# A change to a kernel

A Trainium2 kernel in Tile. Each change is traced through the code before it is run; then its result is given, and at the end why.

## The inputs

The reference program's inputs, by name, type and shape:

~~~text
L0_attn_x: float32 [8, 1024, 256]
L0_attn_w_qkv: float32 [768, 256]
L0_attn_w_proj: float32 [256, 256]
L0_attn_b_proj: float32 [256]
L0_ffn_gate_w: float32 [16, 256]
L0_ffn_gate_b: float32 [16]
L0_ffn_We1: float32 [16, 256, 128]
L0_ffn_be1: float32 [16, 128]
L0_ffn_We2: float32 [16, 128, 256]
L0_ffn_be2: float32 [16, 256]
L0_ffn_We3: float32 [16, 256, 128]
L0_ffn_be3: float32 [16, 128]
L0_ffn_ws1: float32 [256, 256]
L0_ffn_bs1: float32 [256]
L0_ffn_ws2: float32 [256, 256]
L0_ffn_bs2: float32 [256]
L0_ffn_ws3: float32 [256, 256]
L0_ffn_bs3: float32 [256]
~~~

## The kernel

This version passes the check below. Parts that the changes do not touch are left out, as marked.

~~~python
from contextlib import ExitStack
from functools import partial
import concourse.bass as bass
import concourse.tile as tile
from concourse import mybir
from concourse.ap import dram_disjoint_views
from concourse.masks import make_identity
from concourse._compat import with_exitstack
F32 = mybir.dt.float32
I32 = mybir.dt.int32
BF16 = mybir.dt.bfloat16
U32 = mybir.dt.uint32
AF = mybir.ActivationFunctionType
ALU = mybir.AluOpType
AX = mybir.AxisListType
PSUM = bass.MemoryType.PSUM
P = 128
BIG = 3.0e38
LN_EPS = 1e-5
ATTN_EPS = 1.1920928955078125e-07
@with_exitstack
def macaron_kernel(
# ... lines 23 to 39 left out
):
    nc = tc.nc
    B, N, D = x.shape
    E = wexp.shape[1]
    WROW = wexp.shape[2]
    HD = 16
    H = D // HD
    NT = N // P
    NC = D // P
    NS = ws1.shape[1] // P
    TB = 512
    TPB = TB // P
    NB = N // TB
    NG = 4
    EPG = E // NG
    T = B * N
    K = 2
    RB = 256
    NR = RB // P
    CAP = T + P
    DR = D + 8
    SKIP = 1 << 24
    HT = TPB
    VL = 8
    N1 = ((T - N) * K - E * (RB - 1)) // RB // VL * VL
    N2 = -(-((K * T - E) // P + E - NR * N1) // VL) * VL
    NBLK = N1 + N2 // NR
    NBH = -(-max(N1, N2 + 1) // VL) * VL
    MB = T // P
    USUAL = (K * T) // RB + E // NR // 2 + 1
    GC = P // HT
    const = ctx.enter_context(tc.tile_pool(name="const", bufs=1))
    wp = ctx.enter_context(tc.tile_pool(name="weights", bufs=1))
    xpool = ctx.enter_context(tc.tile_pool(name="xres", bufs=4))
    big = ctx.enter_context(tc.tile_pool(name="big", bufs=3))
    mid = ctx.enter_context(tc.tile_pool(name="mid", bufs=3))
    rp = ctx.enter_context(tc.tile_pool(name="route", bufs=1))
    ps_h = ctx.enter_context(tc.tile_pool(name="ps_h", bufs=2, space=PSUM))
    ps_y = ctx.enter_context(tc.tile_pool(name="ps_y", bufs=2, space=PSUM))
    ps_m = ctx.enter_context(tc.tile_pool(name="ps_m", bufs=2, space=PSUM))
# ... lines 80 to 88 left out
    def load_x(b, src, pieces=1):
        xt = xpool.tile([P, NT, D], F32, tag="x", name=f"x_{b}")
        n = NT // pieces
        for i in range(pieces):
            nc.sync.dma_start(
                out=xt[:, i * n : (i + 1) * n, :], in_=src[:, i * n : (i + 1) * n, :]
            )
        return xt
    xs = {0: load_x(0, x_v[0], 4)}
    ws1_sb = wp.tile([P, NC, NS * P], F32, name="ws1_sb")
    ws3_sb = wp.tile([P, NC, NS * P], F32, name="ws3_sb")
    ws2_sb = wp.tile([P, NS, D], F32, name="ws2_sb")
    nc.sync.dma_start(out=ws1_sb[:], in_=ws1.rearrange("(c p) i -> p c i", p=P))
    nc.sync.dma_start(out=ws3_sb[:], in_=ws3.rearrange("(c p) i -> p c i", p=P))
    gwT = wp.tile([P, NC, GC], F32, name="gwT")
    nc.vector.memset(gwT[:], 0.0)
    nc.sync.dma_start(out=gwT[:, :, 0:E], in_=gate_wT.rearrange("(c p) e -> p c e", p=P))
    bc = const.tile([P, 2 * NS], F32, name="bc")
# ... lines 107 to 109 left out
    gb = const.tile([P, E], F32, name="gb")
    nc.sync.dma_start(out=gb[:], in_=gate_b.partition_broadcast(P))
    hb2 = const.tile([P, D], F32, name="hb2")
    nc.sync.dma_start(out=hb2[:], in_=bs2.partition_broadcast(P))
    nc.vector.tensor_scalar(hb2[:], hb2[:], 0.5, None, ALU.mult)
    bpj = const.tile([P, D], F32, name="bpj")
    nc.sync.dma_start(out=bpj[:], in_=b_proj.partition_broadcast(P))
    wall = wp.tile([P, E, WROW], F32, name="wall")
    wqk_sb = wp.tile([P, NC, 2 * D], F32, name="wqk_sb")
    wv_sb = wp.tile([P, NC, D], F32, name="wv_sb")
    wproj_sb = wp.tile([P, NC, D], F32, name="wproj_sb")
    HALF = TPB * D
    E_KEPT = E - -(-8 * HALF // WROW)
    def lent(i, name):
        o = E_KEPT * WROW + i * HALF
        return wall.rearrange("p e w -> p (e w)")[:, o : o + HALF]
    def load_experts(lo):
        for g in range(4):
            es = slice(lo + g * (E - lo) // 4, lo + (g + 1) * (E - lo) // 4)
            nc.sync.dma_start(out=wall[:, es, :], in_=wexp[:, es, :])
    def load_late_weights():
        load_experts(0)
        nc.sync.dma_start(out=wqk_sb[:], in_=w_qkT.rearrange("(c p) f -> p c f", p=P))
        nc.sync.dma_start(out=wv_sb[:], in_=w_v.rearrange("(c p) f -> p c f", p=P))
        nc.sync.dma_start(out=wproj_sb[:], in_=w_projT.rearrange("(c p) f -> p c f", p=P))
    ident = const.tile([P, P], F32, name="ident")
    make_identity(nc, ident[:])
    eps_ln = const.tile([P, 1], F32, name="eps_ln")
    nc.gpsimd.memset(eps_ln[:], LN_EPS)
    early = rp.tile([P, 1], F32, tag="rstd", name="early", bufs=2)
    nc.scalar.activation(early[:], eps_ln[:], AF.Sqrt)
    def ramp(n, first, step, name):
        t = const.tile([P, n], F32, name=name)
        nc.gpsimd.iota(
            t[:], pattern=[[step, n]], base=first, channel_multiplier=0,
            allow_small_or_imprecise_dtypes=True,
        )
        return t
    rev = ramp(E, E, -1, "rev")
    eoff = ramp(E, 0, CAP, "eoff")
    iblk = ramp(NBH, 0, 1, "iblk")
    gm1 = ramp(NG, -1, 1, "gm1")
    before = const.tile([P, NG, NG], F32, name="before")
    nc.gpsimd.memset(before[:], 1.0)
    nc.gpsimd.affine_select(
        out=before[:], in_=before[:], pattern=[[-1, NG], [1, NG]],
        compare_op=ALU.is_gt, fill=0.0, base=0, channel_multiplier=0,
    )
    headmask = const.tile([P, P // HD, HD], F32, name="headmask")
    nc.gpsimd.memset(headmask[:], 1.0)
    nc.gpsimd.affine_select(
        out=headmask[:], in_=headmask[:], pattern=[[-HD, P // HD], [0, HD]],
        compare_op=ALU.is_ge, fill=0.0, base=0, channel_multiplier=1,
    )
    nc.gpsimd.affine_select(
        out=headmask[:], in_=headmask[:], pattern=[[HD, P // HD], [0, HD]],
        compare_op=ALU.is_ge, fill=0.0, base=HD - 1, channel_multiplier=-1,
    )
    mask2d = headmask.rearrange("p h d -> p (h d)")
    ones = const.tile([P, P], F32, name="ones")
    nc.gpsimd.memset(ones[:], 1.0)
    ones_c = const.tile([P, P], BF16, name="ones_c")
    nc.gpsimd.memset(ones_c[:], 1.0)
    nlow = const.tile([P, P], BF16, name="nlow")
    nc.gpsimd.memset(nlow[:], -1.0)
    nc.gpsimd.affine_select(
        out=nlow[:], in_=nlow[:], pattern=[[-1, P]], compare_op=ALU.is_ge, fill=0.0,
        base=0, channel_multiplier=1,
    )
    scanm = const.tile([P, E, NT], BF16, name="scanm")
    nc.gpsimd.memset(scanm[:], 1.0)
    nc.gpsimd.memset(scanm[:, :, 0:1], 0.0)
    NXT, NXT_KEPT = 6, 2
    shared_room = {}
    def room(name):
        if "pool" in shared_room:
            shared_room.pop("ctx").close()
        shared_room["ctx"] = ExitStack()
        shared_room["pool"] = shared_room["ctx"].enter_context(
            tc.tile_pool(name=name, bufs=1, reuse_waits="tile")
        )
        shared_room["turn"] = 0
    def half(tag, shape, name, dtype=F32):
        if tag == "xnT":
            n = shared_room["turn"] % NXT
            shared_room["turn"] += 1
            if n < NXT - NXT_KEPT:
                return shared_room["pool"].tile(
                    shape, dtype, tag=tag, name=name, bufs=NXT - NXT_KEPT
                )
            return big.tile(shape, dtype, tag=tag, name=name, bufs=NXT_KEPT)
        return big.tile(shape, dtype, tag=tag, name=name, bufs={"xn": 8, "k": 2}[tag])
    def biases(which):
        room(f"biases{which}")
        b2 = shared_room["pool"].tile([P, E, D], F32, tag="b2", name=f"b2_{which}", bufs=1)
        for g in range(4):
            es = slice(g * E // 4, (g + 1) * E // 4)
            nc.sync.dma_start(out=b2[:, es, :], in_=be2[es, :].partition_broadcast(P))
        shared_room["turn"] = NXT - NXT_KEPT
        return b2
    room("rows0")
    ctx.callback(lambda: shared_room["ctx"].close())
    shared_room["turn"] = (NXT - NXT_KEPT - (B - 1) * NB) % NXT
    def layernorm(xt, name, res, width, parts=1):
        n = NT // parts
        for part in range(parts):
            mv = rp.tile([P, n, 2], F32, tag="mv", name=f"mv_{name}_{part}", bufs=2)
            for t in range(n):
                st = rp.tile([P, 6], F32, tag="st", name=f"st_{name}_{part}_{t}", bufs=4)
                nc.vector.bn_stats(out=st[:], in_=xt[:, part * n + t, :])
                nc.vector.bn_aggr(out=mv[:, t, :], in_=st[:])
                if t % 2:
                    yield
            rstd = rp.tile([P, n], F32, tag="rstd", name=f"rstd_{name}_{part}", bufs=2)
            nc.scalar.activation(rstd[:], mv[:, :, 1], AF.Sqrt, bias=eps_ln[:])
            nc.vector.reciprocal(rstd[:], rstd[:])
            nmr = rp.tile([P, n], F32, tag="nmr", name=f"nmr_{name}_{part}", bufs=2)
            nc.vector.scalar_tensor_tensor(
                nmr[:], mv[:, :, 0], -1.0, rstd[:], ALU.mult, ALU.mult
            )
            for i in range(n):
                h, t = divmod(part * n + i, HT)
                if t == 0:
                    res.append(half("xn", [P, HT, width], f"xn_{name}_{h}"))
                    if width == D + 1:
                        nc.gpsimd.memset(res[h][:, :, D : D + 1], 1.0)
                nc.scalar.activation(
                    res[h][:, t, 0:D], xt[:, part * n + i, :], AF.Identity,
# ... lines 238 to 241 left out
    def transposed(xns, name, res, places=None):
        for nb, xn in enumerate(xns):
            xnT = places[nb] if places else half("xnT", [P, NC, TB], f"xnT_{name}_{nb}")
            for c in range(NC):
                pt = ps_m.tile([P, TPB, P], F32, tag="m", name=f"pt_{name}_{nb}_{c}")
                for t in range(TPB):
                    nc.tensor.transpose(
                        pt[:, t, :], xn[:, t, c * P : (c + 1) * P], ident[:]
                    )
                nc.scalar.copy(xnT[:, c, :], pt.rearrange("p t n -> p (t n)"))
            res.append(xnT)
            yield
    def tile_of(halves, c, j):
        return halves[j // HT][:, c, (j % HT) * P : (j % HT + 1) * P]
    def pick_first_max(vals, n, name, oh):
        mx = rp.tile([P, NT], F32, tag="mx", name=f"mx_{name}")
        nc.vector.tensor_reduce(mx[:], vals, axis=AX.X, op=ALU.max)
        nc.vector.tensor_tensor(
            oh, vals, mx[:].unsqueeze(2).to_broadcast([P, NT, n]), ALU.is_equal
        )
        nc.vector.tensor_tensor(
            oh, oh, rev[:, E - n : E].unsqueeze(1).to_broadcast([P, NT, n]), ALU.mult
        )
        nc.vector.tensor_reduce(mx[:], oh, axis=AX.X, op=ALU.max)
        nc.vector.tensor_tensor(
            oh, oh, mx[:].unsqueeze(2).to_broadcast([P, NT, n]), ALU.is_equal
        )
    def layernorm_both(xt, name, res):
        for h in range(NB):
            res.append(half("xn", [P, HT, DR], f"xn_{name}_{h}"))
        tiles = [(xt[:, j, :], res[j // HT][:, j % HT, 0:D]) for j in range(NT)]
        mv = rp.tile([P, HT, 2], F32, tag="mv", name=f"mv_{name}", bufs=2)
        sums = rp.tile([P, HT, 2], F32, tag="mv", name=f"sums_{name}", bufs=2)
        rstd = rp.tile([P, NT], F32, tag="rstd", name=f"rstd_{name}", bufs=2)
        nmr = rp.tile([P, NT], F32, tag="nmr", name=f"nmr_{name}", bufs=2)
        one, two = slice(0, HT), slice(HT, NT)
        for t in range(HT):
            st = rp.tile([P, 6], F32, tag="st", name=f"st_{name}_{t}", bufs=4)
            nc.vector.bn_stats(out=st[:], in_=tiles[t][0])
            nc.vector.bn_aggr(out=mv[:, t, :], in_=st[:])
            x_, xn = tiles[HT + t]
            nc.scalar.activation(xn, x_, AF.Identity, accum_out=sums[:, t, 0:1])
            if t % 2:
                yield
        nc.vector.tensor_scalar(nmr[:, two], sums[:, :, 0], -1.0 / D, None, ALU.mult)
        for t in range(HT):
            x_, xn = tiles[HT + t]
            nc.scalar.activation(
                xn, x_, AF.Square, bias=nmr[:, HT + t : HT + t + 1],
                accum_out=sums[:, t, 1:2],
            )
# ... lines 293 to 298 left out
        nc.vector.reciprocal(rstd[:], rstd[:])
        nc.vector.scalar_tensor_tensor(
            nmr[:, one], mv[:, :, 0], -1.0, rstd[:, one], ALU.mult, ALU.mult
        )
        nc.vector.tensor_tensor(nmr[:, two], nmr[:, two], rstd[:, two], ALU.mult)
        for j, (x_, xn) in enumerate(tiles):
            nc.scalar.activation(
                xn, x_, AF.Identity, bias=nmr[:, j : j + 1], scale=rstd[:, j : j + 1]
            )
            if j % HT == HT - 1:
                yield
    def new_base(which):
        base = rp.tile([P, E], F32, tag="base", name=f"base_{which}", bufs=2)
        nc.gpsimd.tensor_copy(base[:], eoff[:])
        return base
    def route(base, which, b, xns, xnT, fine=False):
        name = f"{which}_{b}"
        pgT = ps_m.tile([P, NB, P], F32, tag="m", name=f"pgT_{name}")
        for nb in range(NB):
            for c in range(NC):
                for t in range(HT):
                    g = slice(t * GC, (t + 1) * GC)
                    nc.tensor.matmul(
                        pgT[g, nb, :], gwT[:, c, :], xnT[nb][:, c, t * P : (t + 1) * P],
                        start=(c == 0), stop=(c == NC - 1), tile_position=(0, t * GC),
                    )
        gT = mid.tile([P, NB, P], F32, tag="hb", name=f"gT_{name}", bufs=3)
        nc.scalar.copy(gT[:], pgT[:])
        yield
        pgs = ps_m.tile([P, NT, GC], F32, tag="m", name=f"pg_{name}")
        for nb in range(NB):
# ... lines 330 to 334 left out
        sm = rp.tile([P, NT], F32, tag="sm", name=f"sm_{name}")
        pr = rp.tile([P, NT, E], F32, tag="pr", name=f"pr_{name}")
        nc.vector.tensor_reduce(sm[:], pg, axis=AX.X, op=ALU.max)
        nc.vector.tensor_tensor(
            pr[:], pg, sm[:].unsqueeze(2).to_broadcast([P, NT, E]), ALU.subtract
        )
        nc.scalar.activation(pr[:], pr[:], AF.Exp)
        nc.vector.tensor_reduce(sm[:], pr[:], axis=AX.X, op=ALU.add)
        nc.vector.reciprocal(sm[:], sm[:])
        nc.vector.tensor_tensor(
            pr[:], pr[:], sm[:].unsqueeze(2).to_broadcast([P, NT, E]), ALU.mult
        )
        yield
        sc = rp.tile([P, NT, E], F32, tag="sc", name=f"sc_{name}")
        nc.vector.tensor_tensor(
            sc[:], pr[:], gb[:].unsqueeze(1).to_broadcast([P, NT, E]), ALU.add
        )
        pairs = sc.rearrange("p j (q two) -> p (j q) two", two=2)
        npair = NT * E // 2
        hi = rp.tile([P, npair], F32, tag="hi", name=f"hi_{name}")
        lo = rp.tile([P, npair], F32, tag="lo", name=f"lo_{name}")
        nc.vector.tensor_tensor(hi[:], pairs[:, :, 0], pairs[:, :, 1], ALU.max)
        nc.vector.tensor_tensor(lo[:], pairs[:, :, 0], pairs[:, :, 1], ALU.min)
        hv = hi.rearrange("p (g two) -> p g two", two=2)
        lv = lo.rearrange("p (g two) -> p g two", two=2)
        gs = rp.tile([P, NT, NG], F32, tag="gs", name=f"gs_{name}")
        g2 = rp.tile([P, NT * NG], F32, tag="g2", name=f"g2_{name}")
        l2 = rp.tile([P, NT * NG], F32, tag="l2", name=f"l2_{name}")
        gsv = gs.rearrange("p j g -> p (j g)")
        nc.vector.tensor_tensor(l2[:], lv[:, :, 0], lv[:, :, 1], ALU.max)
        nc.vector.tensor_tensor(g2[:], hv[:, :, 0], hv[:, :, 1], ALU.min)
        nc.vector.tensor_tensor(g2[:], g2[:], l2[:], ALU.max)
        nc.vector.tensor_tensor(gsv, hv[:, :, 0], hv[:, :, 1], ALU.max)
        nc.vector.tensor_tensor(gsv, gsv, g2[:], ALU.add)
        yield
        cg = rp.tile([P, NT, NG, NG], F32, tag="cum", name=f"cg_{name}")
        nc.vector.tensor_tensor(
            cg[:], gs[:].unsqueeze(3).to_broadcast([P, NT, NG, NG]),
            gs[:].unsqueeze(2).to_broadcast([P, NT, NG, NG]), ALU.is_ge,
        )
        nc.vector.tensor_tensor(
            cg[:], cg[:], before[:].unsqueeze(1).to_broadcast([P, NT, NG, NG]), ALU.mult
        )
        won = rp.tile([P, NT, NG], F32, tag="won", name=f"won_{name}")
        lost = rp.tile([P, NT, NG], F32, tag="lost", name=f"lost_{name}")
        nc.vector.tensor_reduce(lost[:], cg.rearrange("p j a g -> p j g a"), axis=AX.X, op=ALU.add)
        nc.vector.tensor_reduce(won[:], cg[:], axis=AX.X, op=ALU.add)
        nc.vector.tensor_tensor(lost[:], lost[:], won[:], ALU.subtract)
        nc.vector.tensor_tensor(
            lost[:], lost[:], gm1[:].unsqueeze(1).to_broadcast([P, NT, NG]), ALU.is_ge
        )
        scv = sc.rearrange("p j (g e) -> p (j g) e", e=EPG)
        nc.vector.scalar_tensor_tensor(
            scv,
            lost.rearrange("p j g -> p (j g)").unsqueeze(2).to_broadcast([P, NT * NG, EPG]),
            -BIG, scv, ALU.mult, ALU.add,
        )
        yield
        oh = rp.tile([P, NT, K, E], F32, tag="oh", name=f"oh_{name}")
        rest = rp.tile([P, NT, E], F32, tag="sel", name=f"rest_{name}")
        pick_first_max(sc[:], E, f"{name}a", oh[:, :, 0, :])
        nc.vector.scalar_tensor_tensor(rest[:], oh[:, :, 0, :], -BIG, sc[:], ALU.mult, ALU.add)
        yield
        pick_first_max(rest[:], E, f"{name}b", oh[:, :, 1, :])
        sel = rp.tile([P, E, NT], BF16, tag="sel", name=f"sel_{name}")
        cum = rp.tile([P, E, NT], BF16, tag="cum", name=f"cum_{name}")
# ... lines 401 to 403 left out
        nc.vector.tensor_tensor_scan(
            cum.rearrange("p e j -> p (e j)"), scanm.rearrange("p e j -> p (e j)"),
            sel.rearrange("p e j -> p (e j)"), 0.0, ALU.mult, ALU.add,
        )
        if fine:
            yield
        pr_ = ps_m.tile([P, E * NT + E], F32, tag="m", name=f"prk_{name}")
        nc.tensor.matmul(
            pr_[:, 0 : E * NT], nlow[:], sel.rearrange("p e j -> p (e j)"),
            start=True, stop=False,
        )
        nc.tensor.matmul(
            pr_[:, 0 : E * NT], ones_c[:], cum.rearrange("p e j -> p (e j)"),
            start=False, stop=True,
        )
        nc.tensor.matmul(
            pr_[:, E * NT : E * NT + E], ones_c[:], cum[:, :, NT - 1], start=True, stop=True
        )
        yield
        tmp2 = rp.tile([P, NT, K, E], F32, tag="tmp", name=f"tmpw_{name}")
        nc.vector.tensor_tensor(
            tmp2[:], oh[:], pr[:].unsqueeze(2).to_broadcast([P, NT, K, E]), ALU.mult
        )
        cw = rp.tile([P, NT, K], F32, tag="cw", name=f"cw_{name}", bufs=2)
        nc.vector.tensor_reduce(cw[:], tmp2[:], axis=AX.X, op=ALU.add)
        rk = rp.tile([P, E, NT], F32, tag="sc", name=f"rk_{name}")
        nc.vector.tensor_tensor(
            rk[:], pr_[:, 0 : E * NT].rearrange("p (e j) -> p e j", j=NT),
            base[:].unsqueeze(2).to_broadcast([P, E, NT]), ALU.add,
        )
        nc.vector.tensor_tensor(base[:], base[:], pr_[:, E * NT : E * NT + E], ALU.add)
        tmp = rp.tile([P, NT, K, E], F32, tag="tmp", name=f"tmp_{name}")
        nc.vector.tensor_tensor(
            tmp[:], oh[:],
            rk.rearrange("p e j -> p j e").unsqueeze(2).to_broadcast([P, NT, K, E]),
            ALU.mult,
        )
        row = rp.tile([P, NT, K], F32, tag="row", name=f"row_{name}")
        nc.vector.tensor_reduce(row[:], tmp[:], axis=AX.X, op=ALU.add)
        rowi = rp.tile([P, NT, K], I32, tag="rowi", name=f"rowi_{name}", bufs=2)
        nc.vector.tensor_copy(rowi[:], row[:])
        yield
        for k in range(K):
            for nb in range(NB):
                xn = xns[nb]
                js = slice(nb * HT, (nb + 1) * HT)
                nc.gpsimd.iota(
                    xn[:, :, D:DR], pattern=[[1, HT], [0, DR - D]],
                    base=k * T + b * N + nb * HT, channel_multiplier=NT,
                    allow_small_or_imprecise_dtypes=True,
                )
                nc.gpsimd.tensor_scalar(
                    xn[:, :, D + 1 : D + 2], cw[:, js, k : k + 1], 0.5, None, ALU.mult
                )
                for t in range(HT):
                    j = nb * HT + t
                    v = xs_views[(b * NT + j) * K + k]
                    nc.gpsimd.indirect_dma_start(
                        out=v[:, :],
                        out_offset=bass.IndirectOffsetOnAxis(
                            ap=rowi[:, j, k : k + 1], axis=0
                        ),
                        in_=xn[:, t, :], in_offset=None,
                    )
                    if fine:
                        yield
                if not fine:
                    yield
    def counts(base, name, unit):
        cnt = rp.tile([1, E], F32, tag="cnt", name=f"cnt_{name}", bufs=2)
        nc.vector.tensor_tensor(cnt[:], base[0:1, :], eoff[0:1, :], ALU.subtract)
        nc.vector.tensor_scalar(cnt[:], cnt[:], 1.0 / unit, None, ALU.mult)
        return cnt
    def whole(cnt, name, op):
        more = half("xn", [1, E, MB], f"more_{name}")
        nc.vector.tensor_tensor(
            more[:], cnt[:].unsqueeze(2).to_broadcast([1, E, MB]),
            iblk[0:1, 0:MB].unsqueeze(1).to_broadcast([1, E, MB]), op,
        )
        nblk = rp.tile([1, E], F32, tag="nb", name=f"nb_{name}")
        nc.vector.tensor_reduce(nblk[:], more[:], axis=AX.X, op=ALU.add)
        return nblk
    def listed(nblk, off, name, res, unit):
        end = rp.tile([1, E], F32, tag="end", name=f"end_{name}")
        nc.vector.tensor_tensor_scan(end[:], ones[0:1, 0:E], nblk[:], 0.0, ALU.mult, ALU.add)
        after = half("xn", [1, NBH, E], f"after_{name}", BF16)
        nc.vector.tensor_tensor(
            after[:], iblk[0:1, :].unsqueeze(2).to_broadcast([1, NBH, E]),
            end[:].unsqueeze(1).to_broadcast([1, NBH, E]), ALU.is_ge,
        )
        lists = half("xn", [1, 3, NBH], f"lists_{name}")
        ev, rv, ok = (lists[:, i, :] for i in range(3))
        nc.vector.tensor_reduce(ev, after[:], axis=AX.X, op=ALU.add)
        yield
        step = nblk
        if off is not None:
            step = rp.tile([1, E], F32, tag="step", name=f"step_{name}")
# ... lines 501 to 504 left out
        nc.vector.tensor_tensor(
            after[:], after[:], step[:].unsqueeze(1).to_broadcast([1, NBH, E]), ALU.mult
        )
        nc.vector.tensor_reduce(rv, after[:], axis=AX.X, op=ALU.add)
        yield
        nc.vector.tensor_scalar(ok, ev, float(E), float(unit), ALU.is_lt, ALU.mult)
        nc.vector.tensor_tensor(rv, iblk[0:1, :], rv, ALU.subtract)
        if off is not None:
            nc.vector.tensor_tensor(
                rv, rv, off[:, 0:1].to_broadcast([1, NBH]), ALU.add
            )
        nc.vector.tensor_tensor(rv, rv, ok, ALU.mult)
        nc.vector.scalar_tensor_tensor(rv, ev, float(CAP), rv, ALU.mult, ALU.add)
        if off is not None:
            nc.vector.tensor_copy(rv[:, N2 : N2 + 1], end[:, E - 1 : E])
        rmap = rp.tile([1, NBH], I32, tag="rmap", name=f"rmap_{name}", bufs=2)
        nc.vector.tensor_copy(rmap[:], rv)
        nc.vector.tensor_scalar(ev, ev, float(E - 1), None, ALU.min)
        emap = rp.tile([1, NBH], I32, tag="emap", name=f"emap_{name}", bufs=2)
        nc.vector.tensor_copy(emap[:], ev)
        res.append((emap, rmap))
        yield
    def first_map(base, which):
        name = f"{which}a"
        cnt = counts(base, name, RB)
        nc.vector.tensor_scalar(cnt[:], cnt[:], -1.0, None, ALU.add)
        nblk = whole(cnt, name, ALU.is_ge)
        maps = []
        for _ in listed(nblk, None, name, maps, RB):
            pass
        end = rp.tile([1, E], F32, tag="done", name=f"done_{name}", bufs=2)
        nc.vector.tensor_tensor_scan(end[:], ones[0:1, 0:E], nblk[:], 0.0, ALU.mult, ALU.add)
        nc.vector.tensor_tensor(end[:], end[:], nblk[:], ALU.subtract)
        nc.vector.tensor_scalar(end[:], end[:], -1.0, float(N1), ALU.mult, ALU.add)
        nc.vector.tensor_scalar(end[:], end[:], 0.0, None, ALU.max)
        nc.vector.tensor_tensor(end[:], end[:], nblk[:], ALU.min)
        nc.vector.tensor_scalar(end[:], end[:], float(NR), None, ALU.mult)
        fill = half("xn", [P, DR], f"fill_{which}")
        nc.gpsimd.memset(fill[:], 0.0)
        nc.gpsimd.memset(fill[:, D : D + 1], float(SKIP))
        return maps, end, fill
    def second_map(base, which, maps, done):
        name = f"{which}b"
        last = rp.tile([1, E], I32, tag="last", name=f"last_{which}")
        nc.vector.tensor_copy(last[:], base[0:1, :])
        nblk = whole(counts(base, name, P), name, ALU.is_gt)
        nc.vector.tensor_tensor(nblk[:], nblk[:], done[:], ALU.subtract)
        yield last
        yield from listed(nblk, done, name, maps, P)
    def fill_up(last, fill):
        v = xs_views[B * NT * K + E]
        nc.sync.dma_start(out=v[E * CAP : E * CAP + P, :], in_=fill[:])
        for e in range(E):
            if e % VL == 0:
                _, lv = nc.values_load_multi_w_load_instructions(
                    last[0:1, e : e + VL], engines=[mybir.EngineType.SP],
                    min_val=0, max_val=E * CAP - P,
                    skip_runtime_bounds_check_because="counts of rows are at most all tokens",
                )
            v = xs_views[B * NT * K + e]
            nc.sync.dma_start(out=v[bass.ds(lv[e % VL], P), :], in_=fill[:])
            if e % 2:
                yield
    ROUTED = 8
    EARLY = 12
    def behind(routing, base, which, maps, done, fill):
        other = second_map(base, which, maps, done)
        last = next(other)
        yield
        fills = fill_up(last, fill)
        live = True
        while live:
            live = False
            for g in (routing, other, fills):
                if next(g, StopIteration) is not StopIteration:
                    live = True
                    yield
    def blocks(maps, which, routing, steps, between, tail):
        ENG = mybir.EngineType
        W2 = 2 * NC * P + 2
        evals, rvals = {}, {}
        xg, wc, at, xgT, hh = {}, {}, {}, {}, {}
        b2 = biases(which) if which == 0 else None
        def values(i):
            n, lst = (NR, 1) if i >= N1 else (1, 0)
            emap, rmap = maps[lst]
            o = (i - lst * N1) * n // VL * VL
# ... lines 592 to 605 left out
        def begins(i):
            return i % VL == 0 if i < N1 else (i - N1) % (VL // NR) == 0
        def rows(i):
            xg[i] = mid.tile([P, NR, DR], F32, tag="u1", name=f"xg_{which}_{i}", bufs=4)
            if i < N1:
                src = xs_views[B * NT * K + E + 1] if i else xs_d
                nc.sync.dma_start(
                    out=xg[i][:],
                    in_=src[bass.ds(rvals[i][0], RB), :].rearrange("(p s) d -> p s d", s=NR),
                )
                return
            for s in range(NR):
                nc.sync.dma_start(
                    out=xg[i][:, s, :], in_=xs_d[bass.ds(rvals[i][s], P), :]
                )
        def weights(i):
            if i < N1:
                wc[i] = big.tile([P, 1, W2], F32, tag="wc", name=f"wc_{which}_{i}", bufs=3)
            else:
                wc[i] = half("xn", [P, NR, W2], f"wc_{which}_{i}")
            for s, e in enumerate(evals[i]):
                copy = nc.scalar.copy if s else nc.vector.tensor_copy
                copy(wc[i][:, s : s + 1, :], wall[:, bass.ds(e, 1), 0:W2])
        def transpose(i):
            pt = ps_m.tile([P, NC, RB], F32, tag="m", name=f"pxg_{which}_{i}")
            for s in range(NR):
                for c in range(NC):
                    nc.tensor.transpose(
                        pt[:, c, s * P : (s + 1) * P], xg[i][:, s, c * P : (c + 1) * P],
                        ident[:],
                    )
            xgT[i] = mid.tile([P, NC, RB], F32, tag="u2", name=f"xgT_{which}_{i}", bufs=4)
            nc.scalar.copy(xgT[i][:], pt[:])
            at[i] = mid.tile([P, NR, 2], F32, tag="at", name=f"at_{which}_{i}", bufs=8)
            nc.vector.tensor_copy(at[i][:, :, 0:1].bitcast(I32), xg[i][:, :, D : D + 1])
            nc.vector.tensor_copy(at[i][:, :, 1:2], xg[i][:, :, D + 1 : D + 2])
            xg.pop(i)
        def first(i):
            p1 = ps_h.tile([P, RB], F32, tag="p1", name=f"q1_{which}_{i}")
            p3 = ps_h.tile([P, RB], F32, tag="p3", name=f"q3_{which}_{i}")
            w, t = wc.pop(i), xgT.pop(i)
            n = RB // len(evals[i])
            parts = [(s, slice(s * n, (s + 1) * n)) for s in range(RB // n)]
            for pt_, o in ((p1, 0), (p3, NC * P)):
                for s, cs in parts:
                    for c in range(NC):
                        nc.tensor.matmul(
                            pt_[:, cs], w[:, s, o + c * P : o + (c + 1) * P], t[:, c, cs],
                            start=(c == 0), stop=(c == NC - 1),
                        )
            h = mid.tile([P, RB], F32, tag="hb", name=f"hb_{which}_{i}", bufs=3)
            for s, cs in parts:
                nc.scalar.activation(h[:, cs], p1[:, cs], AF.Silu, bias=w[:, s, W2 - 2 : W2 - 1])
                nc.vector.scalar_tensor_tensor(
                    h[:, cs], p3[:, cs], w[:, s, W2 - 1 : W2], h[:, cs], ALU.add, ALU.mult
                )
            hh[i] = h
        def second(i):
            py = ps_y.tile([P, NR, D], F32, tag="y", name=f"qy_{which}_{i}")
            yo = mid.tile([P, NR, D], F32, tag="u3", name=f"yo_{which}_{i}", bufs=4)
            h, a = hh.pop(i), at.pop(i)
            w2s = [wall[:, bass.ds(e, 1), W2 : W2 + D] for e in evals[i]]
            b2c = []
            rest = mid.tile([P, NR], F32, tag="rest", name=f"rest_{which}_{i}", bufs=2)
            for s, e in enumerate(evals[i]):
                copy = nc.scalar.copy if s else nc.vector.tensor_copy
                b2c.append(
                    mid.tile([P, 1, D], F32, tag="ksb", name=f"b2c_{which}_{i}_{s}", bufs=2)
                )
                copy(b2c[s][:], b2[:, bass.ds(e, 1), :])
            for s in range(NR):
                nc.tensor.matmul(
                    py[:, s : s + 1, :], h[:, s * P : (s + 1) * P], w2s[s % len(w2s)],
                    start=True, stop=True,
                )
            for s in range(NR):
# ... lines 682 to 685 left out
                )
                nc.gpsimd.indirect_dma_start(
                    out=ys_views[i * NR + s][:, :],
                    out_offset=bass.IndirectOffsetOnAxis(
                        ap=a[:, s, 0:1].bitcast(I32), axis=0
                    ),
                    in_=yo[:, s, :], in_offset=None,
                    bounds_check=K * T - 1, oob_is_err=False,
                )
        AHEAD = 5
        TURNED = 2
        BEHIND = 2
        def pipeline(lo, hi):
            nonlocal b2
            if not begins(lo):
                values(lo)
# ... lines 702 to 710 left out
            if hi < lo + AHEAD:
                transpose(lo)
            if b2 is None:
                b2 = biases(which)
            weights(lo)
            weights(lo + 1)
# ... lines 717 to 746 left out
    def hidden(xnT, s, h, name):
        p1 = ps_h.tile([P, TB], F32, tag="p1", name=f"p1_{name}_{s}")
        p3 = ps_h.tile([P, TB], F32, tag="p3", name=f"p3_{name}_{s}")
# ... lines 750 to 759 left out
    def add_bias(xh):
        nc.vector.tensor_tensor(
            xh, xh, hb2[:].unsqueeze(1).to_broadcast([P, HT, D]), ALU.add
        )
    def outputs(xh, hs, name):
        for t0 in range(0, TPB, 2):
            py = ps_y.tile([P, 2, D], F32, tag="y", name=f"py_{name}_{t0}")
# ... lines 767 to 776 left out
    def spare(name):
        return big.tile([P, TB], F32, tag="wc", name=name, bufs=3)
    def half_of(xt, nb):
        return xt[:, nb * HT : (nb + 1) * HT, :]
    def shared_units(xt, xnT, name, late_bias=False):
        for nb in range(NB):
# ... lines 783 to 786 left out
            for s in range(NS):
                if late_bias and nb == 0:
                    hs.append(spare(f"hs_{name}_{nb}_{s}"))
                else:
                    hs.append(
                        mid.tile([P, TB], F32, tag="u2", name=f"hs_{name}_{nb}_{s}", bufs=4)
# ... lines 793 to 798 left out
    def combine(which, b, xt):
        for j in range(0, NT, 2):
            for k in range(K):
                y = mid.tile([P, 2, D], F32, tag="u1", name=f"y_{which}_{b}_{j}_{k}", bufs=4)
                nc.sync.dma_start(out=y[:], in_=ys_v[k, b, :, j : j + 2, :])
                nc.vector.tensor_tensor(
                    xt[:, j : j + 2, :], xt[:, j : j + 2, :], y[:], ALU.add
                )
            yield
    def attention_k(b, axn, axnT):
# ... lines 809 to 812 left out
        pgs = [
            ps_h.tile([P, D + 1], F32, tag="p3", name=f"pgs_{b}_{c}") for c in range(NC)
        ]
        for j in range(NT):
# ... lines 817 to 819 left out
            pk = ps_h.tile([P, 2, D], F32, tag="p1", name=f"pk_{b}_{j}")
# ... lines 821 to 833 left out
        gk = big.tile([P, NC, D + 1], F32, tag="wc", name=f"gk_{b}", bufs=3)
# ... lines 835 to 838 left out
    def attention_q(b, xt):
# ... lines 840 to 843 left out
        dg = mid.tile([P, NC, P], F32, tag="hb", name=f"dg_{b}", bufs=3)
# ... lines 845 to 848 left out
        pks = ps_y.tile([P, D], F32, tag="y", name=f"pks_{b}")
# ... lines 850 to 853 left out
        ksb = mid.tile([P, D], F32, tag="ksb", name=f"ksb_{b}", bufs=2)
        nc.scalar.copy(ksb[:], pks[:])
        pgt = ps_m.tile([P, NC, D], F32, tag="m", name=f"pgt_{b}")
# ... lines 857 to 861 left out
        gs = big.tile([P, NC, D], F32, tag="wc", name=f"gsum_{b}", bufs=3)
# ... lines 863 to 865 left out
        for nb in range(NB):
            den = rp.tile([P, HT, H], F32, tag="den", name=f"den_{b}_{nb}", bufs=1)
# ... lines 868 to 881 left out
        cm = mid.tile([P, NC, P], F32, tag="hb", name=f"cm_{b}", bufs=3)
        for c2 in range(NC):
            pcx = ps_y.tile([P, P], F32, tag="y", name=f"pcx_{b}_{c2}")
# ... lines 885 to 890 left out
        mm = big.tile([P, NC, D], F32, tag="wc", name=f"mm_{b}", bufs=3)
        for c2 in range(NC):
            pm = ps_y.tile([P, D], F32, tag="y", name=f"pm_{b}_{c2}")
# ... lines 894 to 900 left out
        for j in range(0, NT, 2):
            pp = ps_y.tile([P, 2, D], F32, tag="y", name=f"pp_{b}_{j}")
# ... lines 903 to 910 left out
    def part(gen, n):
        for _ in range(n):
            next(gen, None)
            yield
    def run(*gens):
        live = [g for g in gens if g is not None]
        while live:
            for g in list(live):
                if next(g, StopIteration) is StopIteration:
                    live.remove(g)
    def weave(many, few):
        run(many and groups(many, 5), few and groups(few, 2))
    def groups(gen, n):
        live = True
        while live:
            for _ in range(n):
                live = live and next(gen, StopIteration) is not StopIteration
            if live:
                yield
    xns, xnTs = {}, {}
    def normed(which, b):
        xns[b], xnTs[b] = [], []
        parts = NT // 2 if (which, b) == (0, 0) else 1
        if which or b == 0:
            yield from layernorm(xs[b], f"f{which}_{b}", xns[b], DR, parts)
        else:
            yield from layernorm_both(xs[b], f"f{which}_{b}", xns[b])
        yield from transposed(xns[b], f"f{which}_{b}", xnTs[b])
    LATE = 3
    base = new_base(0)
    begun = {}
    def routed(b):
        yield from normed(0, b)
        if b == B - 1:
            begun["maps"] = first_map(base, 0)
        routing = route(base, 0, b, xns.pop(b), xnTs[b], b == B - 1)
        if b == B - 1:
            begun["routing"] = routing
            routing = part(routing, ROUTED)
        yield from routing
    def all_shared():
        for s in range(B - 1):
            yield from shared_units(xs[s], xnTs.pop(s), f"s0_{s}")
            if s < B - LATE:
                nc.sync.dma_start(out=xk_d[s][:], in_=xs.pop(s)[:])
    UNITS = NB * (NS + TPB // 2)
    work = all_shared()
    for r in range(B + 1):
        if r == 1:
            load_late_weights()
        if 2 <= r + 1 < B:
            xs[r + 1] = load_x(r + 1, x_v[r + 1])
        n = 0 if r == 0 else UNITS // 2 if r == 1 else UNITS if r < B else 2 * UNITS
        weave(routed(r) if r < B else None, part(work, n))
    maps, done, fill = begun["maps"]
    last = begun["routing"]
    steps = behind(last, base, 0, maps, done, fill)
    tc.no_sync_barrier()
    def park(b, j):
        nc.sync.dma_start(out=xk_d[b][:, j : j + 1, :], in_=xs[b][:, j : j + 1, :])
    def fetch(b, j):
        if j == 0:
            xs[b] = xpool.tile([P, NT, D], F32, tag="x", name=f"xf_{b}")
        nc.sync.dma_start(out=xs[b][:, j : j + 1, :], in_=xk_d[b][:, j : j + 1, :])
    def by_block(acts):
        res = {}
        for i, a in enumerate(acts):
            res.setdefault(VL + i * (USUAL - 2 * VL) // len(acts), []).append(a)
        return res
    def steps_of(gen, n):
        for _ in range(n):
            next(gen)
# ... lines 983 to 987 left out
    s = B - 1
    late = shared_units(xs[s], xnTs.pop(s), f"s0_{s}", True)
    blocks(maps, 0, last, steps, by_block(moves), partial(steps_of, late, NS))
    for b in range(B - LATE, B - 1):
        xs.pop(b)
    tc.no_sync_barrier()
    room("rows1")
    base = new_base(1)
    axns, products, last = {}, {}, []
    def begin(b):
        axns[b] = ([], [])
        adds = combine(0, b, xs[b])
        norm = layernorm(xs[b], f"a{b}", axns[b][0], D + 1, NT // 2 if b == 0 else 1)
        for _ in adds:
            yield
            if b == 0:
                next(norm)
        yield from norm
        yield from transposed(axns[b][0], f"a{b}", axns[b][1])
    def finish(b):
        if b < B - LATE:
            nc.sync.dma_start(out=xk_d[b][:], in_=xs[b][:])
        yield from normed(1, b)
        if b < B - LATE:
            xs.pop(b)
            for nb in range(NB):
                nc.sync.dma_start(out=xt_d[b][nb], in_=xnTs[b][nb][:])
        if b == B - 1:
            last.extend(first_map(base, 1))
        routing = route(base, 1, b, xns.pop(b), xnTs[b], b == B - 1)
        if b == B - 1:
            last.append(routing)
            routing = part(routing, ROUTED)
        yield from routing
    for r in range(B + 3):
        s = r - 4
        run(
            late if r == 0 else None,
            finish(r - 3) if r >= 3 else None,
            attention_q(r - 2, xs[r - 2]) if 2 <= r <= B + 1 else None,
            begin(r) if r < B else None,
            shared_units(xs[s], xnTs.pop(s), f"s1_{s}") if s >= B - LATE else None,
        )
        if 1 <= r <= B:
            run(attention_k(r - 1, *axns.pop(r - 1)))
        if r == 0:
            nc.sync.dma_start(out=xk_d[B - 1][:], in_=xs.pop(B - 1)[:])
        if LATE <= r + 1 < B:
            xs[r + 1] = load_x(r + 1, xk_d[r + 1])
        if r == B + 1:
            load_experts(E_KEPT)
    s = B - 1
    run(shared_units(xs[s], xnTs.pop(s), f"s1_{s}"))
    tc.no_sync_barrier()
    own = [(b, nb) for b in range(B - LATE) for nb in range(NB)]
    NH = len(own)
# ... lines 1044 to 1046 left out
    def reload_part(b, nb, c):
        if c == 0:
            xnTs[b].append(half("xnT", [P, NC, TB], f"xnTr_{b}_{nb}"))
        nc.sync.dma_start(out=xnTs[b][nb][:, c, :], in_=xt_d[b][nb][:, c, :])
    def fetch_half(b, nb, t):
        if t == 0:
            xh[b, nb] = half("k", [P, HT, D], f"xf_{b}_{nb}")
        j = nb * HT + t
        nc.sync.dma_start(out=xh[b, nb][:, t : t + 1, :], in_=xk_d[b][:, j : j + 1, :])
    def halves(b):
        for nb in range(NB):
            xh[b, nb] = half_of(xs[b], nb)
    def first(h, s):
        if s == 0:
            hs[h] = []
        b, nb = own[h]
        name = f"hs_s1_{h}_{s}"
        hs[h].append(mid.tile([P, TB], F32, tag="u1", name=name, bufs=4) if h else spare(name))
        hidden(xnTs[b][nb], s, hs[h][s], f"s1_{h}")
    def first_half():
        for s in range(NS):
            first(0, s)
# ... lines 1069 to 1071 left out
        partial(reload_part, 0, nb, c) for nb in range(NB) for c in range(NC)
    ]
    maps, done, fill, routing = last
    blocks(
        maps, 1, routing, behind(routing, base, 1, maps, done, fill), by_block(moves), first_half
    )
    waiting = [(b, nb) for b in range(B - LATE, B) for nb in range(NB)]
# ... lines 1079 to 1083 left out
    def load_ys(u):
        b, nb = order[u]
        for k in range(K):
            ys[u, k] = half("xn", [P, HT, D], f"y_1_{u}_{k}")
            nc.sync.dma_start(
                out=ys[u, k][:], in_=ys_v[k, b, :, nb * HT : (nb + 1) * HT, :]
            )
    def store(key, what):
        left[key].discard(what)
        if left[key]:
            return
        b, nb = key
        if key != own[-1]:
            nc.gpsimd.dma_start(out=half_of(out_v[b], nb), in_=xh[key][:])
        if b >= B - LATE and nb == NB - 1 and todo:
            n = todo.pop(0)
            xs[n] = load_x(n, xk_d[n])
            halves(n)
    def add_ys(u):
        x_ = xh[order[u]]
        for k in range(K):
            nc.vector.tensor_tensor(x_[:], x_[:], ys.pop((u, k))[:], ALU.add)
        if u + 4 < len(order):
            load_ys(u + 4)
        store(order[u], "y")
    def reload(b):
        for nb in range(NB):
            for c in range(NC):
                reload_part(b, nb, c)
    room("rows2")
    AT_HAND = NXT // NB
# ... lines 1115 to 1146 left out
_SHAPE = (8, 1024, 256)
def kernel(**inputs):
# ... lines 1149 to 1153 left out
    E, NS = f("be1").shape[0], f("bs1").shape[0] // P
    D = f("We1").shape[1]
# ... lines 1156 to 1162 left out
        axis=2,
# ... lines 1164 to 1184 left out
    for name, v in given.items():
        v = _np.ascontiguousarray(v)
        arrays[f"in_{name}_dram"] = v
        args.append(
            nc.dram_tensor(
# ... lines 1190 to 1192 left out
    args.append(nc.dram_tensor("out_0_dram", _SHAPE, F32, kind="ExternalOutput").ap())
# ... lines 1194 to 1198 left out
~~~

## The check

Each version is built for the chip and then run in the instruction-level simulator with its race detector on. The run must end, and the outputs must be finite and agree with the reference within bounds. A version can fail by a data race, a semaphore race, a deadlock, NaN or inf, wrong values, a read of memory that it has not written, or a refusal by the build. The simulator fills memory that was never written with NaN and refuses most reads of bytes that still belong to an earlier tile. Tile gives a tile its slot at its first write; tiles of one tag take their slots in the order in which the code first writes them, while other ready work may be reordered; a deadlock over slots is found when the kernel is built.

## Change 1, to the kernel above

~~~diff
--- before.py
+++ after.py
@@ -204,7 +204,8 @@
         b2 = shared_room["pool"].tile([P, E, D], F32, tag="b2", name=f"b2_{which}", bufs=1)
         for g in range(4):
             es = slice(g * E // 4, (g + 1) * E // 4)
-            nc.sync.dma_start(out=b2[:, es, :], in_=be2[es, :].partition_broadcast(P))
+            queue = nc.scalar if which else nc.sync
+            queue.dma_start(out=b2[:, es, :], in_=be2[es, :].partition_broadcast(P))
         shared_room["turn"] = NXT - NXT_KEPT
         return b2
     room("rows0")
@@ -311,6 +312,11 @@
         base = rp.tile([P, E], F32, tag="base", name=f"base_{which}", bufs=2)
         nc.gpsimd.tensor_copy(base[:], eoff[:])
         return base
+    place = const.tile([P, NT, K], F32, name="place")
+    nc.gpsimd.iota(
+        place[:], pattern=[[1, NT], [T, K]], base=0, channel_multiplier=NT,
+        allow_small_or_imprecise_dtypes=True,
+    )
     def route(base, which, b, xns, xnT, fine=False):
         name = f"{which}_{b}"
         pgT = ps_m.tile([P, NB, P], F32, tag="m", name=f"pgT_{name}")
@@ -358,7 +364,7 @@
         hv = hi.rearrange("p (g two) -> p g two", two=2)
         lv = lo.rearrange("p (g two) -> p g two", two=2)
         gs = rp.tile([P, NT, NG], F32, tag="gs", name=f"gs_{name}")
-        g2 = rp.tile([P, NT * NG], F32, tag="g2", name=f"g2_{name}")
+        g2 = rp.tile([P, NT * NG], F32, tag="won", name=f"g2_{name}")
         l2 = rp.tile([P, NT * NG], F32, tag="l2", name=f"l2_{name}")
         gsv = gs.rearrange("p j g -> p (j g)")
         nc.vector.tensor_tensor(l2[:], lv[:, :, 0], lv[:, :, 1], ALU.max)
@@ -424,8 +430,9 @@
         nc.vector.tensor_tensor(
             tmp2[:], oh[:], pr[:].unsqueeze(2).to_broadcast([P, NT, K, E]), ALU.mult
         )
-        cw = rp.tile([P, NT, K], F32, tag="cw", name=f"cw_{name}", bufs=2)
-        nc.vector.tensor_reduce(cw[:], tmp2[:], axis=AX.X, op=ALU.add)
+        cw = rp.tile([P, NT, K, 2], F32, tag="cw", name=f"cw_{name}", bufs=2)
+        nc.vector.tensor_scalar(cw[:, :, :, 0], place[:], float(b * N), None, ALU.add)
+        nc.vector.tensor_reduce(cw[:, :, :, 1], tmp2[:], axis=AX.X, op=ALU.add)
         rk = rp.tile([P, E, NT], F32, tag="sc", name=f"rk_{name}")
         nc.vector.tensor_tensor(
             rk[:], pr_[:, 0 : E * NT].rearrange("p (e j) -> p e j", j=NT),
@@ -447,14 +454,9 @@
             for nb in range(NB):
                 xn = xns[nb]
                 js = slice(nb * HT, (nb + 1) * HT)
-                nc.gpsimd.iota(
-                    xn[:, :, D:DR], pattern=[[1, HT], [0, DR - D]],
-                    base=k * T + b * N + nb * HT, channel_multiplier=NT,
-                    allow_small_or_imprecise_dtypes=True,
-                )
-                nc.gpsimd.tensor_scalar(
-                    xn[:, :, D + 1 : D + 2], cw[:, js, k : k + 1], 0.5, None, ALU.mult
-                )
+                if k == 0 and which == 0:
+                    nc.gpsimd.memset(xn[:, :, D + 2 : DR], 0.0)
+                nc.gpsimd.tensor_copy(xn[:, :, D : D + 2], cw[:, js, k, :])
                 for t in range(HT):
                     j = nb * HT + t
                     v = xs_views[(b * NT + j) * K + k]
@@ -638,7 +640,9 @@
             nc.scalar.copy(xgT[i][:], pt[:])
             at[i] = mid.tile([P, NR, 2], F32, tag="at", name=f"at_{which}_{i}", bufs=8)
             nc.vector.tensor_copy(at[i][:, :, 0:1].bitcast(I32), xg[i][:, :, D : D + 1])
-            nc.vector.tensor_copy(at[i][:, :, 1:2], xg[i][:, :, D + 1 : D + 2])
+            nc.vector.tensor_scalar(
+                at[i][:, :, 1:2], xg[i][:, :, D + 1 : D + 2], 0.5, None, ALU.mult
+            )
             xg.pop(i)
         def first(i):
             p1 = ps_h.tile([P, RB], F32, tag="p1", name=f"q1_{which}_{i}")
@@ -1019,10 +1023,10 @@
             last.append(routing)
             routing = part(routing, ROUTED)
         yield from routing
+    run(late)
     for r in range(B + 3):
         s = r - 4
         run(
-            late if r == 0 else None,
             finish(r - 3) if r >= 3 else None,
             attention_q(r - 2, xs[r - 2]) if 2 <= r <= B + 1 else None,
             begin(r) if r < B else None,
~~~

### Trace

1. The diff, in order.
- `biases`: the four loads of `b2` (tag "b2", shared-room pool) move to the ACT queue when `which` is 1.
- `place`: a new const tile [P, NT, K], F32, filled once by a Pool iota.
- `g2`: its tag changes from "g2" to "won" in `rp`, bufs=1.
- `cw`: grows to [P, NT, K, 2]. Plane 0 holds the destination index, plane 1 the weight.
- Scatter preparation: the iota over `xn[:, :, D:DR]` and the scaled write of column D+1 are removed. In their place come a memset of `D+2:DR` under `k == 0 and which == 0`, and a two-column copy.
- `transpose(i)`: the factor 0.5 is now applied when `at` is written.
- `run(late)`: moves ahead of the r loop.

2. Sizes. `_SHAPE` gives B=8, N=1024, D=256. Hence NT=8, HT=TPB=4, NB=2, T=8192, K=2 and DR=264. One "xn" row is 264 fp32 wide, and a full tile [P, 4, 264] takes 4224 bytes per partition. `place` adds 64 bytes, and `cw` adds 64 bytes in each of two buffers. The separate 128-byte "g2" slot goes. Growth is tiny.

3. Does `place` give the same index as the removed iota? The old value at (p, t) was k·8192 + b·1024 + nb·4 + t + 8p. The new one is j + k·8192 + 8p, plus `float(b * N)`, with j = nb·4 + t.
- First trip, b=0, k=0, j=0: both give 8p.
- Middle, b=3, k=1, j=5: both give 8192+3072+5+8p.
- Last, b=7, k=1, j=7, p=127: both give 8192+7168+7+1016 = 16383, which is K·T−1.
All are integers below 2^24, so fp32 holds them exactly. Columns D and D+1 agree in order with `cw[:, js, k, :]`.

4. Can `g2` and `won` share one slot? `g2` is last read by `nc.vector.tensor_tensor(gsv, gsv, g2[:], ALU.add)`. `won` is first written later, by the reduce over `cg`, and last read by the subtraction into `lost`. The next route's `g2` is written after that. Both tiles hold 32 fp32 per partition. Each old tile is finished before its successor's first write, so neither a cycle nor a lost value follows.

5. The 0.5. Normal rows now carry the raw weight, and `transpose` multiplies column D+1 once. The fill rows hold zero there, which stays zero, and `SKIP` sits in column D and is still converted by `tensor_copy`. Both `which` values go through the same `transpose`. The left-out part of `second` also consumes `at`, whose contents keep their former meaning. VectorE takes the strided SBUF input and output. Closed.

6. Engines for the new operands. `cw` is written by VectorE in two strided planes and read by Pool in SBUF; Tile tracks both producers. Pool touches no PSUM. The memset of `D+2:DR` and the copy of `D:D+2` are disjoint. At k=1 the copy overwrites columns that k=0's scatters read, so it is a write after reads that Tile orders with semaphores, as it did for the removed iota. The Trainium skill's GPSIMD reference warns that consecutive Pool instructions are no barrier between cores, but here each partition is written by its own core, and the scatter's dependence on them is tracked.

7. `b2` on ACT for `which == 1`. The tile is new in the room and its DMAs wait for old occupants of that room. Those have writers and readers placed earlier in the code, before `blocks(maps, 1, ...)`. Does an ACT wait close a cycle? A cycle would need one of those earlier readers to need a later ACT instruction; the printed order shows none. `pipeline` is partly left out, so its unseen part decides nothing here. Readers of `b2` in `second` are tracked on either queue. The bias load needs no cast or accumulate, so issuing it from ACT is legal.

8. `run(late)` earlier. `late` uses "u2", "wc", `ps_h` and `ps_y` and writes through `xs[7]`. `begin(0)` uses `xs[0]`, "u1", "xn" and `ps_m` in the printed lines. Running `late` to its end before `begin(0)` removes interleaving only, and `xs.pop(B - 1)` still follows at r=0. The left-out part of `shared_units` is not needed for this. No new waiting loop appears.

9. Who writes `xn[:, :, D+2:DR]`, six columns, before the scatter reads them? The reader is `in_=xn[:, t, :]`, the whole 264-wide row.
- `which=0`, b=0, nb=0, k=0: the memset runs, then the copy, and all columns above 255 are covered. At nb=1 the same. At k=1 the same tile still holds the zeros. b=7 repeats it.
- `which=1`, b=0, nb=0, k=0: the condition `which == 0` is false, so no memset runs. The copy writes columns 256 and 257 only.

10. Does another line write 258 to 263 in round one? `normed(1, b)` takes the branch `if which or b == 0`, which is `layernorm(xs[b], ..., DR, parts)`. It makes a new `half("xn", [P, HT, width], ...)`. Its memset is guarded by `if width == D + 1`, false for DR=264. The activation writes `res[h][:, t, 0:D]`. Lines 238 to 241 are left out; they contain the rest of that activation call, and nothing printed suggests a writer of these columns. `transposed` only reads columns below 256. The removed iota over `D:DR` was the writer for both rounds.

11. Could zeros left by round zero serve? The tile is a new one under the "xn" tag with eight slots. In between, the same slots hold `more`, `after`, `lists`, `fill`, block weights [P, NR, W2], and the attention tiles [P, 4, 257], whose row step is 257 rather than 264. So bytes at columns 258 to 263 belong to an earlier tile, with its layout, and are not written in the new one. The downstream kernel uses only columns up to D+1 of each gathered row, so the values might be harmless, but the read itself is of bytes the new tile never wrote. The first scatter in `route(base, 1, 0, ...)`, reached from `finish(0)` at r=3, performs it.

12. Weighing. The index arithmetic, shared tag, scale, ACT loads and reordered `late` close. The missing writer of columns 258 to 263 in round one is met on every schedule and does not depend on timing. The forecast is a refused read of another tile's bytes at the first scatter of the second round.

Verdict before the run: it reads memory that it has not written, or goes out of bounds (chance of passing: 4 in 100).

### Result

The version read memory that it had not written, or went out of bounds.

~~~text
RuntimeError: Attempt to read data for sbuf tensor xn_f1_0_0_6771 (id: 1124) accessed memory that's potentially conflicting with
  - wc_0_63_5487 (line 201, id: 906)
~~~

## Trying a fix

Steps 9 to 11 found this fault: `xn_f1_0_0` is the reader tile (id 1124), and `wc_0_63` (line 201, id 906) the earlier tile in its "xn" slot. Columns 258 to 263 need a writer in both rounds; dropping `and which == 0` supplies it.

~~~diff
--- before.py
+++ after.py
@@ -455,5 +455,5 @@
                 xn = xns[nb]
                 js = slice(nb * HT, (nb + 1) * HT)
-                if k == 0 and which == 0:
+                if k == 0:
                     nc.gpsimd.memset(xn[:, :, D + 2 : DR], 0.0)
                 nc.gpsimd.tensor_copy(xn[:, :, D : D + 2], cw[:, js, k, :])
~~~

In both rounds every new row tile now gets columns 0 to 255 from the normalisation, 256 and 257 from the copy, and 258 to 263 from the memset, before its first scatter. At k=1 the zeros remain. No tile or byte of space is added; the Pool write waits only for earlier uses of that slot. The remaining risk is a fault hidden behind the refused read, such as the ACT loads of `b2` in round one or the moved `run(late)`, which looks small. Chance of passing: 92 in 100.

The patched version passed the check.

The run confirms that the six padding columns, written in both rounds, cure the refused read. The patched version was not run on a chip. The patch gives up only the change's skipping of the memset in the second round; the rest of the change stays. No second place needs mending in the printed lines: `fill` is set over its whole width before its own DMAs. The risks the forecast named did not show in the check.

## Why change 1 failed

The rule comes from the check's text: most reads may touch neither memory never written nor bytes that still belong to an earlier tile, and here that holds whether or not anyone uses the values. Before the change, the iota over `xn[:, :, D:DR]` protected the scatters: it ran for each `k` in both rounds and filled every column that the normalisation leaves out.

On a chip (not run), the printed code suggests no wrong output from the failing version: the stale words travel as row padding, and `transpose` takes only columns up to D + 1. By the printed lines only the checker objects.

The trace in hindsight. The forecast was right, by the real cause. Step 9 decided it by asking who writes columns 258 to 263 when `which` is 1; steps 10 and 11 hold as well. Step 10 rested partly on the left-out lines inside `layernorm`, and the result supports its reading of them. The patched version keeps `place`, the shared "won" tag, the moved 0.5, the ACT loads and the earlier `run(late)`, so the doubts closed in steps 3 to 8 are settled for the check, not for a chip.

To carry over. When a write that covered padding columns is narrowed or made conditional, check every newly allocated tile in each round against everything that a later instruction reads of it, a DMA or any other, even if nobody uses the padding. Zeros written in an earlier round do not belong to a new tile under a shared tag.
